# A change to a kernel

A Trainium2 kernel in raw Bass. Each change is traced through the code before it is run; then its result is given, and at the end why.

## The inputs

From the reference program:

~~~python
kernel_name = 'mk_xattn_seq_d1_seqx_r4_36b155'
~~~

The reference program's inputs, by name, type and shape:

~~~text
x: float32 [1, 2048, 256]
ctx_768: float32 [1, 1601, 192]
L0_xattn_Wq1: float32 [256, 1024]
L0_xattn_Wk1: float32 [256, 1024]
L0_xattn_Wv1: float32 [256, 1024]
L0_xattn_Wo1: float32 [1024, 256]
L0_xattn_bo1: float32 [256]
L0_xattn_Wq2: float32 [256, 1024]
L0_xattn_Wk2: float32 [192, 1024]
L0_xattn_Wv2: float32 [192, 1024]
L0_xattn_Wo2: float32 [1024, 256]
L0_xattn_bo2: float32 [256]
L0_xattn_Wp: float32 [256, 2048]
L0_xattn_bp: float32 [2048]
L0_xattn_Wf: float32 [1024, 256]
L0_xattn_bf: float32 [256]
L0_xattn_g1: float32 [256]
L0_xattn_b1: float32 [256]
L0_xattn_g2: float32 [256]
L0_xattn_b2: float32 [256]
L0_xattn_g3: float32 [256]
L0_xattn_b3: float32 [256]
~~~

## The kernel

This version passes the check below. Parts that the changes do not touch are left out, as marked.

~~~python
from contextlib import ExitStack
import concourse.bass as bass
from concourse import mybir
FP32 = mybir.dt.float32
FP32R = mybir.dt.float32r
ALU = mybir.AluOpType
ACT = mybir.ActivationFunctionType
AX = mybir.AxisListType
P = 128
HALF = P // 2
BANK = 512
TOKENS, DIM, CTX_TOKENS, CTX_DIM = 2048, 256, 1601, 192
HEADS, HEAD_DIM = 16, 64
# ... lines 14 to 17 left out
DIM_TILES = DIM // P
TOKEN_TILES = TOKENS // P
CHUNKS = TOKENS // BANK
PAIRS = HEADS // 2
UNITS = PAIRS * CHUNKS
PERIOD = 2 * CHUNKS
Q_TILES = BANK // P
MAX_TILES = 2 * Q_TILES * 4
# ... lines 26 to 28 left out
FF_TILES = FF // P
class Unit:
    def __init__(self, u, i=None):
        self.u, self.i = u, i
        self.chunk = u % CHUNKS
        self.parity = u % 2
        self.pair_parity = (u // CHUNKS) % 2
        self.first = u == 0 and i is None
        self.has_next = i is not None or u < UNITS - 1
        self.has_next_pair = i is not None or u < UNITS - CHUNKS
    def at(self, value, per_period):
        return value if self.i is None else self.i * per_period + value
def units(eng):
    yield Unit(0)
    loops = (UNITS - 1) // PERIOD
    with eng.Fori(0, loops) as i:
        for u in range(1, PERIOD + 1):
            yield Unit(u, i)
    for u in range(1 + loops * PERIOD, UNITS):
        yield Unit(u)
class Attention:
    def __init__(self, name, keys, key_chunks, max_chunks, key_rows, slots, max_steps, dve_adds):
        self.name, self.keys = name, keys
        self.steps = -(-keys // P)
        self.tile_keys = [min(P, keys - t * P) for t in range(self.steps)]
        self.key_chunks = key_chunks
# ... lines 55 to 59 left out
        self.max_at = {t: [] for t in range(self.steps)}
# ... lines 61 to 66 left out
        self.number, n = {}, 0
# ... lines 68 to 78 left out
        self.period_jobs = self.number[PERIOD + 1, "q"] - self.number[1, "q"]
        self.all_jobs = n
    def jobs_at(self, unit, t):
        names = []
        for slot, name in self.slots:
            if slot == t:
                if name in ("q", "row0", "row1") and not unit.has_next:
                    continue
                if name in ("kv0", "kv1"):
                    if not unit.has_next_pair:
                        continue
                    which = 2 * (unit.chunk % 2) + int(name[2])
                    name = ("k" if unit.chunk < 2 else "v") + str(which)
                if name in ("sum", "y0", "y1") and unit.first:
                    continue
                names.append(name)
        return names
    def job(self, unit, name):
        return unit.at(self.number[unit.u, name], self.period_jobs)
    def step(self, unit, t):
        return unit.at(unit.u * self.steps + t, PERIOD * self.steps)
    def adder(self, unit, t):
        back = 0 if t >= 0 else 1
        s = t + back * self.steps
        for kind, adds in (("dve", self.dve_adds), ("pool", self.pool_adds)):
            for n, group in enumerate(adds):
                if s in group:
                    return kind, unit.at((unit.u - back) * len(adds) + n + 1, PERIOD * len(adds))
def wait(eng, sem, value):
    if not isinstance(value, int) or value > 0:
        eng.wait_ge(sem, value)
def xattn_block(nc, x, ctx_768, Wq1, Wk1, Wv1, Wo1, bo1, Wq2, Wk2, Wv2, Wo2, bo2, Wp, bp, Wf, bf,
# ... lines 111 to 123 stand in the diff
    x_dram = x.rearrange("b (t p) d -> p (b t) d", p=P)
    out_dram = out.rearrange("b (t p) d -> p (b t) d", p=P)
    ctx_rows = ctx_768.rearrange("b t d -> (b t) d")
    wq_dram = [w.rearrange("(c p) n -> p c n", p=P) for w in (Wq1, Wq2)]
    wo_dram = [w.rearrange("(r p) n -> p r n", p=P) for w in (Wo1, Wo2)]
    ctx = ExitStack()
    with ctx:
        def sb(name, shape, dtype=FP32, stack=ctx):
            return stack.enter_context(nc.sbuf_tensor(name, shape, dtype))
        def sem(name):
            return ctx.enter_context(nc.semaphore(name))
        x_sb = sb("x_sb", [P, TOKEN_TILES, DIM])
        xn_t = sb("xn_t", [P, DIM_TILES, TOKENS])
        ctx_t = sb("ctx_t", [P, 2, CTX_TOKENS])
        q_hi = [[sb(f"q_hi{b}{a}", [P, BANK], FP32R) for a in range(2)] for b in range(2)]
        q_lo = [[sb(f"q_lo{b}{a}", [HALF + 1, BANK], FP32R) for a in range(2)] for b in range(2)]
        v_sb = sb("v_sb", [P, 2, TOKEN_TILES, P])
        probs = sb("probs", [P, RING, 2, BANK])
        pool_sum = sb("pool_sum", [P, 2, BANK])
        dve_sum = sb("dve_sum", [P, 2, 2, BANK])
        w_q = [[sb(f"w_q{l}{b}", [P, DIM_TILES, P]) for b in range(2)] for l in range(2)]
        w_k = [[sb(f"w_k{l}{b}", [P, DIM_TILES, P]) for b in range(2)] for l in range(2)]
        w_v = [[sb(f"w_v{l}{b}", [P, DIM_TILES, P]) for b in range(2)] for l in range(2)]
        w_o = [[sb(f"w_o{l}{b}", [P, DIM]) for b in range(2)] for l in range(2)]
        o_raw = sb("o_raw", [P, 2, BANK])
        o_norm = sb("o_norm", [P, BANK])
# ... lines 150 to 155 stand in the diff
        eps_col = sb("eps_col", [P, 1])
        gains = sb("gains", [P, 3, DIM_TILES])
        shifts = sb("shifts", [P, 3, DIM_TILES])
        bias_b = sb("bias_b", [P, 3, DIM])
        bp_sb = sb("bp_sb", [P, 2 * FF_TILES])
        stats = sb("stats", [P, TOKEN_TILES, 6])
        moments = sb("moments", [P, TOKEN_TILES, 2])
        std = sb("std", [P, TOKEN_TILES])
        rstd = sb("rstd", [P, TOKEN_TILES])
        attn_memory = ExitStack()
        k_hi_lo = [[sb(f"k_hi_lo{b}{a}", [P, TOKENS], FP32R, attn_memory) for a in range(2)] for b in range(2)]
        k_hi_one = [[sb(f"k_hi_one{b}{a}", [HALF + 1, TOKENS], FP32R, attn_memory) for a in range(2)]
                    for b in range(2)]
        attn_memory.close()
        w_p = sb("w_p", [P, DIM_TILES, 2 * FF])
        w_f = sb("w_f", [P, FF_TILES, DIM])
        gelu_sb = sb("gelu_sb", [P, 2, BANK])
        hidden = sb("hidden", [P, FF_TILES, BANK])
        xn_stage = probs[:, :, :, :].rearrange("p r a n -> p (r a n)").rearrange("p (t d) -> p t d", d=DIM)
        ctx_stage = v_sb[:, :, :, :].rearrange("p b t n -> p (b t n)")[:, 0:CTX_TILES * CTX_DIM].rearrange(
# ... lines 176 to 185 stand in the diff
        ff_loaded = sem("ff_loaded")
        qkv_loaded = [[sem(f"qkv_loaded{l}{b}") for b in range(2)] for l in range(2)]
        wo_loaded = [[sem(f"wo_loaded{l}{b}") for b in range(2)] for l in range(2)]
# ... lines 189 to 200 left out
        ctx_ready = sem("ctx_ready")
        bias_added = sem("bias_added")
        scores_ready = [sem(f"scores_ready{l}") for l in range(2)]
        probs_ready = [sem(f"probs_ready{l}") for l in range(2)]
        values_used = [sem(f"values_used{l}") for l in range(2)]
        max_tile_ready = [sem(f"max_tile_ready{l}") for l in range(2)]
        max_tile_taken = [sem(f"max_tile_taken{l}") for l in range(2)]
# ... lines 208 to 213 stand in the diff
        sums_merged = [sem(f"sums_merged{l}") for l in range(2)]
        out_copied = [sem(f"out_copied{l}") for l in range(2)]
        out_normed = [sem(f"out_normed{l}") for l in range(2)]
# ... lines 217 to 221 left out
        result_ready = sem("result_ready")
        out_stored = sem("out_stored")
        QKV_DMAS = [3, 5]
# ... lines 225 to 230 stand in the diff
            def load_qkv(l, b, cols):
                s = qkv_loaded[l][b]
                sp.dma_start(w_q[l][b][:, :, :], wq_dram[l][:, :, cols]).then_inc(s, 16)
                for w, dram in ((w_k, (Wk1, Wk2)[l]), (w_v, (Wv1, Wv2)[l])):
                    if l == 0:
                        sp.dma_start(w[l][b][:, :, :],
                                     dram.rearrange("(c p) n -> p c n", p=P)[:, :, cols]).then_inc(s, 16)
                    else:
                        for c, rows in enumerate(cross_attn.key_rows):
                            sp.dma_start(w[l][b][0:rows, c, :], dram[c * P:c * P + rows, cols]).then_inc(s, 16)
            for g in range(4):
                sp.dma_start(x_sb[:, 4 * g:4 * g + 4, :], x_dram[:, 4 * g:4 * g + 4, :]).then_inc(x_loaded[g], 16)
            for n, (g, b) in enumerate(((g1, b1), (g2, b2), (g3, b3))):
                sp.dma_start(gains[:, n, :], g.rearrange("(c p) -> p c", p=P), allow_slow_non_contiguous=True).then_inc(vec_loaded, 16)
                sp.dma_start(shifts[:, n, :], b.rearrange("(c p) -> p c", p=P), allow_slow_non_contiguous=True).then_inc(vec_loaded, 16)
            for n, b in enumerate((bo1, bo2, bf)):
                sp.dma_start(bias_b[:, n, :], b.partition_broadcast(P)).then_inc(vec_loaded, 16)
            sp.dma_start(bp_sb[:, :], bp.rearrange("(f p) -> p f", p=P), allow_slow_non_contiguous=True).then_inc(vec_loaded, 16)
            load_qkv(0, 0, slice(0, P))
            full = (CTX_TILES - 1) * P
            sp.dma_start(ctx_stage[:, 0:CTX_TILES - 1, :],
                         ctx_rows[0:full, :].rearrange("(t p) d -> p t d", p=P)).then_inc(ctx_loaded, 16)
            sp.dma_start(ctx_stage[0:CTX_LAST, CTX_TILES - 1, :], ctx_rows[full:CTX_TOKENS, :]).then_inc(ctx_loaded, 16)
            load_qkv(0, 1, slice(P, 2 * P))
            for l in range(2):
                for b in range(2):
# ... lines 257 to 273 stand in the diff
            with sp.Fori(0, CHUNKS) as q:
                sp.wait_ge(result_ready, q * 2 + 2)
                sp.dma_start(out_dram[:, bass.ds(q * 4, 4), :], x_sb[:, bass.ds(q * 4, 4), :]).then_inc(out_stored, 16)
            sp.wait_ge(out_stored, 16 * CHUNKS)
        @block.gpsimd
        def _(pool):
            nc.gpsimd.memset(ident[:, :], 0.0).then_inc(ident_zeroed, 1)
            pool.wait_ge(ident_zeroed, 1)
            nc.gpsimd.affine_select(out=ident[:, :], in_=ident[:, :], compare_op=ALU.not_equal, fill=1.0,
# ... lines 283 to 290 left out
            def attention(l, A):
                for unit in units(pool):
                    for n, group in enumerate(A.pool_adds):
                        s = group[-1]
                        rows = A.tile_keys[s]
                        slots = [(unit.u * A.steps + t) % RING for t in group]
                        if n == 0 and not unit.first:
                            pool.wait_ge(sums_merged[l], unit.at(unit.u, PERIOD))
                        if n > 0:
                            pool.wait_ge(pool_added[l], unit.at(unit.u * len(A.pool_adds) + n,
                                                                PERIOD * len(A.pool_adds)))
                        pool.wait_ge(probs_ready[l], unit.at(2 * (unit.u * A.steps + s) + 2, 2 * PERIOD * A.steps))
                        first = probs[0:rows, slots[0], :, :] if n == 0 else pool_sum[0:rows, :, :]
                        nc.gpsimd.tensor_tensor(pool_sum[0:rows, :, :], first, probs[0:rows, slots[-1], :, :],
                                                ALU.add).then_inc(pool_added[l], 1)
            add_bias(0)
            attention(0, self_attn)
            add_bias(1)
            attention(1, cross_attn)
            add_bias(2)
        @block.tensor
        def _(pe):
            def layer_norm(n):
                if n == 0:
                    pe.wait_ge(ident_ready, 1)
                for g in range(4):
                    for c in range(DIM_TILES):
                        k = 2 * g + c
# ... lines 319 to 325 stand in the diff
                pe.wait_ge(ctx_loaded, 32)
                for g in range(4):
                    for c, rows in enumerate(cross_attn.key_rows):
                        k = 2 * g + c
                        pe.wait_ge(xn_ready, 8)
                        wait(pe, ctx_ready, k - 3)
# ... lines 332 to 338 stand in the diff
                src = xn_t if l == 0 else ctx_t
                def scores(unit, t):
                    m = A.tile_keys[t]
# ... lines 342 to 357 stand in the diff
                    pe.wait_ge(probs_ready[l], unit.at(2 * (unit.u * A.steps + t) + 2, 2 * PERIOD * A.steps))
                    if t == 0 and not unit.first:
                        pe.wait_ge(out_copied[l], unit.at(unit.u, PERIOD))
                    for a in range(2):
                        last = nc.tensor.matmul(out_bank[a * HALF:(a + 1) * HALF, :],
                                                v_sb[0:m, unit.pair_parity, t, a * HALF:(a + 1) * HALF],
                                                probs[0:m, slot, a, :], start=(t == 0), stop=(t == A.steps - 1))
                    last.then_inc(values_used[l], 1)
                def max_tile(unit, n):
# ... lines 367 to 382 stand in the diff
                        chunk = nxt % CHUNKS
                        for c in range(DIM_TILES):
                            last = nc.tensor.matmul(work[:, :], w_q[l][(nxt // CHUNKS) % 2][:, c, :],
                                                    xn_t[:, c, chunk * BANK:(chunk + 1) * BANK],
                                                    start=(c == 0), stop=(c == DIM_TILES - 1))
                    elif name[0] == "k":
                        if name == "k0":
                            pe.wait_ge(qkv_loaded[l][pair % 2],
                                       unit.at(16 * QKV_DMAS[l] * (pair // 2 + 1), 16 * QKV_DMAS[l]))
                        start, width = A.key_chunks[int(name[1])]
                        for c, rows in enumerate(A.key_rows):
                            last = nc.tensor.matmul(work[:, 0:width], w_k[l][pair % 2][0:rows, c, :],
                                                    src[0:rows, c, start:start + width],
                                                    start=(c == 0), stop=(c == DIM_TILES - 1))
                    elif name[0] == "v":
                        for t in range(4 * int(name[1]), min(4 * int(name[1]) + 4, A.steps)):
                            m = A.tile_keys[t]
                            for c, rows in enumerate(A.key_rows):
                                last = nc.tensor.matmul(work[0:m, (t % 4) * P:(t % 4 + 1) * P],
# ... lines 402 to 404 left out
                    elif name == "sum":
                        pe.wait_ge(sums_merged[l], unit.at(unit.u, PERIOD))
                        prev = (unit.u - 1) % 2
                        for a in range(2):
                            last = nc.tensor.matmul(work[a * HALF:(a + 1) * HALF, :], ones[:, 0:HALF],
                                                    dve_sum[:, prev, a, :], start=True, stop=True)
                    elif name[0] == "y":
                        prev_pair = (unit.u - 1) // CHUNKS
                        if name == "y0":
                            pe.wait_ge(out_normed[l], unit.at(unit.u, PERIOD))
                            if (unit.u - 1) % CHUNKS == 0:
                                pe.wait_ge(wo_loaded[l][prev_pair % 2], unit.at(16 * (prev_pair // 2 + 1), 16))
                        for k in range(2):
                            i = 2 * int(name[1]) + k
                            last = nc.tensor.matmul(work[:, k * DIM:(k + 1) * DIM], o_norm[:, i * P:(i + 1) * P],
                                                    w_o[l][prev_pair % 2][:, :], start=True, stop=True)
# ... lines 421 to 429 stand in the diff
                if l == 0:
                    pe.wait_ge(ctx_ready, 8)
                    pe.wait_ge(key_ones, 4)
                pe.wait_ge(consts_set, 1)
                for name in ("k0", "k1", "k2", "k3", "q", "v0", "v1", "v2", "v3"):
                    job(before, name)
                for n in range(MAX_TILES):
                    max_tile(before, n)
                job(before, "row0")
# ... lines 439 to 454 stand in the diff
                    job(after, name)
            layer_norm(0)
            turn_context()
            attention(0, self_attn)
            layer_norm(1)
            attention(1, cross_attn)
            layer_norm(2)
            pe.wait_ge(xn_ready, 24)
# ... lines 463 to 469 stand in the diff
                            last = nc.tensor.matmul(dst[:, :], w_p[:, c, col:col + P],
                                                    xn_t[:, c, bass.ds(q * BANK, BANK)],
                                                    start=(c == 0), stop=(c == DIM_TILES - 1))
                        last.then_inc(s, 1)
                for j in range(2):
                    wait(pe, result_ready, q * 2 + (j - 1))
                    pe.wait_ge(hidden_done, q * FF_TILES + FF_TILES)
                    for k in range(2):
                        i = 2 * j + k
                        for f in range(FF_TILES):
                            last = nc.tensor.matmul(max_banks[j][:, k * DIM:(k + 1) * DIM],
                                                    hidden[:, f, i * P:(i + 1) * P], w_f[:, f, :],
                                                    start=(f == 0), stop=(f == FF_TILES - 1))
                    last.then_inc(down_ready, 1)
            feed_forward(0)
            with pe.Fori(1, CHUNKS) as q:
                feed_forward(q)
        @block.scalar
        def _(act):
            def layer_norm(n):
# ... lines 490 to 494 left out
                if n == 0:
                    act.wait_ge(vec_loaded, 160)
                for g in range(4):
# ... lines 498 to 504 stand in the diff
                for g in range(4):
                    for c, rows in enumerate(cross_attn.key_rows):
                        k = 2 * g + c
# ... lines 508 to 514 stand in the diff
                    slot = (unit.u * A.steps + t) % RING
                    for a in range(2):
                        act.wait_ge(scores_ready[l], unit.at(2 * (unit.u * A.steps + t) + a + 1,
                                                             2 * PERIOD * A.steps))
                        if a == 0 and not (unit.first and t < RING):
# ... lines 520 to 546 stand in the diff
                        tiles = min(4, A.steps - t0)
                        m = A.tile_keys[t0]
                        nc.scalar.copy(v_sb[0:m, pair_parity, t0:t0 + tiles, :],
# ... lines 550 to 557 stand in the diff
                for unit in units(act):
                    for t in range(A.steps):
# ... lines 560 to 565 stand in the diff
            for b in range(2):
                for a in range(2):
                    for n in range(TOKENS // BANK):
                        last = nc.scalar.copy(k_hi_one[b][a][HALF:HALF + 1, n * BANK:(n + 1) * BANK], one_row[:, :])
                    last.then_inc(key_ones, 1)
            attention(0, self_attn)
            layer_norm(1)
            attention(1, cross_attn)
            layer_norm(2)
            def gelu(q):
# ... lines 576 to 582 stand in the diff
                gelu(q)
        @block.vector
        def _(dve):
# ... lines 586 to 588 left out
            def layer_norm(n):
                if n > 0:
                    dve.wait_ge(work_taken[n - 1], layers[n - 1].all_jobs)
# ... lines 592 to 599 left out
                for g in range(4):
                    dve.wait_ge(std_done, 4 * n + g + 1)
                    nc.vector.reciprocal(rstd[:, 4 * g:4 * g + 4], std[:, 4 * g:4 * g + 4]).then_inc(rstd_done, 1)
# ... lines 603 to 606 left out
            def attention(l, A):
                def take_max(unit, n):
                    nxt = unit.u + 1
# ... lines 610 to 616 stand in the diff
                        heads = slice(a * Q_TILES, (a + 1) * Q_TILES)
                        nc.vector.tensor_reduce(query_max[:, heads], part_max[:, heads, :], AX.X,
                                                ALU.max).then_inc(head_max_ready[l], 1)
                def add_probs(unit, n):
                    group = A.dve_adds[n]
                    s = group[-1]
                    rows = A.tile_keys[s]
                    slots = [(unit.u * A.steps + t) % RING for t in group]
                    sums = dve_sum[0:rows, unit.parity, :, :]
                    dve.wait_ge(probs_ready[l], unit.at(2 * (unit.u * A.steps + s) + 2, 2 * PERIOD * A.steps))
                    if n > 0:
                        dve.wait_ge(dve_added[l], unit.at(unit.u * len(A.dve_adds) + n, PERIOD * len(A.dve_adds)))
# ... lines 629 to 637 stand in the diff
                    dve.wait_ge(dve_added[l], unit.at(unit.u * len(A.dve_adds), PERIOD * len(A.dve_adds)))
# ... lines 639 to 644 stand in the diff
                        for a in range(2):
                            if name == "q":
                                hi = q_hi[nxt % 2][a][0:HALF, :]
                                lo, width = q_lo[nxt % 2][a][0:HALF, :], BANK
                            else:
                                start, width = A.key_chunks[int(name[1])]
                                both = k_hi_lo[pair_parity][a]
                                hi, lo = both[0:HALF, start:start + width], both[HALF:P, start:start + width]
                            last = nc.vector.tensor_tensor(lo, work[a * HALF:(a + 1) * HALF, 0:width],
                                                           hi.bitcast(FP32), ALU.subtract)
# ... lines 655 to 661 stand in the diff
                                                ALU.mult).then_inc(out_normed[l], 1)
                    elif name[0] == "y":
                        t = 4 * ((unit.u - 1) % CHUNKS) + 2 * int(name[1])
                        rows = x_sb[:, t:t + 2, :]
# ... lines 666 to 697 stand in the diff
            attention(1, cross_attn)
            layer_norm(2)
            def feed_forward(q):
                for f in range(FF_TILES):
# ... lines 702 to 708 stand in the diff
                    dve.wait_ge(down_ready, q * 2 + (j + 1))
                    rows = x_sb[:, bass.ds(q * 4 + 2 * j, 2), :]
                    nc.vector.tensor_tensor(rows, rows, max_banks[j][:, :].rearrange("p (t d) -> p t d", d=DIM),
# ... lines 712 to 714 left out
            with dve.Fori(1, CHUNKS) as q:
# ... lines 716 to 735 left out
~~~

## The check

Each version is built for the chip and then run in the instruction-level simulator with its race detector on. The run must end, and the outputs must be finite and agree with the reference within bounds. A version can fail by a data race, a semaphore race, a deadlock, NaN or inf, wrong values, a read of memory that it has not written, or a refusal by the build. The simulator fills memory that was never written with NaN and refuses most reads of bytes that still belong to an earlier tile. The race detector takes semaphore waits and drains, with what follows from them, as order. Queue order serves between TensorE's matmuls and transposes, except in the row-tile case below; on another engine it does not order a compute instruction's write after an earlier compute instruction's read, whatever the distance. It also counts as data races, when nothing orders them, two engines on one PSUM bank and 32-partition quadrant, reads included; two matmuls from different row tiles of one tiling mode into one bank and quadrant; and two Pool instructions in which different Q7 cores both read or both write the same 16 partitions, the cores being counted from each operand's start partition. A wait on an engine's compute instruction covers its earlier compute instructions. Most reads of SBUF or PSUM bytes last written under another tensor's name are refused, padding included.

## Change 1, to the kernel above

~~~diff
--- before.py
+++ after.py
@@ -111,13 +111,13 @@
                 g1, b1, g2, b2, g3, b3, out):
     self_attn = Attention(
         "self", TOKENS, [(BANK * j, BANK) for j in range(4)], [(BANK * j, BANK) for j in range(4)], [P, P],
-        [(0, "q"), (2, "kv0"), (4, "sum"), (6, "y0"), (7, "y1"), (9, "kv1"), (10, "row0"), (15, "row1")],
+        [(0, "q"), (2, "kv0"), (4, "sum"), (7, "y0"), (8, "y1"), (10, "kv1"), (12, "row0"), (14, "row1")],
         (3, 14), [(0, 1), (6,), (11,)])
     width = -(-CTX_TOKENS // 8) * 2
     cross_attn = Attention(
         "cross", CTX_TOKENS, [(BANK * j, min(BANK, CTX_TOKENS - BANK * j)) for j in range(4)],
         [(min(j * (width - 2), CTX_TOKENS - width), width) for j in range(4)], [P, CTX_DIM - P],
-        [(0, "q"), (2, "kv0"), (4, "sum"), (6, "y0"), (7, "y1"), (8, "kv1"), (9, "row0"), (12, "row1")],
+        [(0, "q"), (2, "kv0"), (4, "sum"), (7, "y0"), (8, "y1"), (9, "kv1"), (10, "row0"), (11, "row1")],
         (3, 11), [(0, 1), (5,), (9,)])
     assert cross_attn.max_chunks[-1][0] + width == CTX_TOKENS
     layers = [self_attn, cross_attn]
@@ -150,6 +150,7 @@
         sum_recip = sb("sum_recip", [P, BANK])
         part_max = sb("part_max", [P, 2 * Q_TILES, 4])
         query_max = sb("query_max", [P, 2 * Q_TILES])
+        max_rows = [sb(f"max_rows{a}", [Q_TILES, P], FP32R) for a in range(2)]
         ident = sb("ident", [P, P])
         ones = sb("ones", [P, P])
         one_row = sb("one_row", [1, BANK])
@@ -176,10 +177,11 @@
             "p (t d) -> p t d", d=CTX_DIM)
         def bank(name):
             return ctx.enter_context(nc.psum_tensor(name, [P, BANK], FP32))
-        score_banks = [bank(f"scores{n}") for n in range(4)]
-        max_banks = [bank(f"max_scores{n}") for n in range(2)]
+        score_banks = [bank(f"scores{n}") for n in range(2)]
+        max_banks = [bank(f"max_scores{n}") for n in range(4)]
         out_bank = bank("attn_out")
-        work = bank("work")
+        work_bank = bank("work")
+        four_banks = [work_bank, out_bank] + score_banks
         x_loaded = [sem(f"x_loaded{g}") for g in range(4)]
         ctx_loaded = sem("ctx_loaded")
         vec_loaded = sem("vec_loaded")
@@ -208,6 +210,9 @@
         head_max_ready = [sem(f"head_max_ready{l}") for l in range(2)]
         work_ready = [sem(f"work_ready{l}") for l in range(2)]
         work_taken = [sem(f"work_taken{l}") for l in range(2)]
+        queries_doubled = [sem(f"queries_doubled{l}") for l in range(2)]
+        keys_doubled = [sem(f"keys_doubled{l}") for l in range(2)]
+        rows_placed = [[sem(f"rows_placed{l}{a}") for a in range(2)] for l in range(2)]
         hi_ready = [sem(f"hi_ready{l}") for l in range(2)]
         pool_added = [sem(f"pool_added{l}") for l in range(2)]
         dve_added = [sem(f"dve_added{l}") for l in range(2)]
@@ -225,6 +230,8 @@
         SPLITS = PERIOD + 8
         def split_number(A, unit_u, name):
             return sum(1 for (u, n), k in A.number.items() if n[0] in "qk" and k < A.number[unit_u, name])
+        def job_bank(A, unit, name):
+            return four_banks[A.number[-1, name] % 4] if unit.u < 0 and name[0] != "r" else work_bank
         block = ctx.enter_context(nc.Block())
         @block.sync
         def _(sp):
@@ -257,17 +264,45 @@
                     sp.dma_start(w_o[l][b][:, :], wo_dram[l][:, b, :]).then_inc(wo_loaded[l][b], 16)
             for b in range(2):
                 load_qkv(1, b, slice(b * P, b * P + P))
+            def attention(l, A):
+                def job(unit, name):
+                    nxt = unit.u + 1
+                    if name == "q":
+                        sp.wait_ge(hi_ready[l], unit.at(split_number(A, unit.u, name) + 1, SPLITS))
+                        for a in range(2):
+                            q = q_hi[nxt % 2][a]
+                            sp.dma_start(q[HALF:P, :].bitcast(FP32), q[0:HALF, :].bitcast(FP32)).then_inc(queries_doubled[l], 16)
+                    elif name[0] == "k":
+                        sp.wait_ge(hi_ready[l], unit.at(split_number(A, unit.u, name) + 1, SPLITS))
+                        start, width = A.key_chunks[int(name[1])]
+                        b = (unit.u // CHUNKS + 1) % 2
+                        for a in range(2):
+                            sp.dma_start(k_hi_one[b][a][0:HALF, start:start + width].bitcast(FP32),
+                                         k_hi_lo[b][a][0:HALF, start:start + width].bitcast(FP32)).then_inc(keys_doubled[l], 16)
+                    elif name[:3] == "row":
+                        a = int(name[3])
+                        sp.wait_ge(work_taken[l], A.job(unit, name) + 1)
+                        for i in range(Q_TILES):
+                            sp.dma_start(q_lo[nxt % 2][a][HALF:HALF + 1, i * P:(i + 1) * P].bitcast(FP32),
+                                         max_rows[a][i:i + 1, :].bitcast(FP32)).then_inc(rows_placed[l][a], 16)
+                before = Unit(-1)
+                for name in ("k0", "k1", "k2", "k3", "q", "row0", "row1"):
+                    job(before, name)
+                for unit in units(sp):
+                    for t in range(A.steps):
+                        for name in A.jobs_at(unit, t):
+                            job(unit, name)
+                            if name == "q" and unit.chunk == 2 and unit.u // CHUNKS + 2 < PAIRS:
+                                sp.wait_ge(work_ready[l], A.job(unit, "q") + 1)
+                                b = unit.pair_parity
+                                load_qkv(l, b, bass.ds(unit.at((unit.u // CHUNKS + 2) * P, 2 * P), P))
+                            if name == "y1" and unit.chunk == 0 and unit.u >= CHUNKS and unit.has_next_pair:
+                                sp.wait_ge(work_ready[l], A.job(unit, "y1") + 1)
+                                pair = unit.u // CHUNKS + 1
+                                sp.dma_start(w_o[l][pair % 2][:, :], wo_dram[l][:, bass.ds(unit.at(pair, 2), 1), :]
+                                             .rearrange("p r n -> p (r n)")).then_inc(wo_loaded[l][pair % 2], 16)
             for l, A in enumerate(layers):
-                with sp.Fori(0, (PAIRS - 2) // 2) as i:
-                    for k in range(2):
-                        used = Unit(CHUNKS * k + 2, i)
-                        sp.wait_ge(work_ready[l], A.job(used, "q") + 1)
-                        col = i * (2 * P) + (2 + k) * P
-                        load_qkv(l, k, bass.ds(col, P))
-                        used = Unit(CHUNKS * (k + 1), i)
-                        sp.wait_ge(work_ready[l], A.job(used, "y1") + 1)
-                        sp.dma_start(w_o[l][k][:, :], wo_dram[l][:, bass.ds(i * 2 + (2 + k), 1), :].rearrange(
-                            "p r n -> p (r n)")).then_inc(wo_loaded[l][k], 16)
+                attention(l, A)
             sp.wait_ge(scores_ready[1], 2 * UNITS * cross_attn.steps)
             sp.dma_start(w_p[:, :, :], Wp.rearrange("(c p) n -> p c n", p=P)).then_inc(ff_loaded, 16)
             sp.dma_start(w_f[:, :, :], Wf.rearrange("(f p) n -> p f n", p=P)).then_inc(ff_loaded, 16)
@@ -319,7 +354,7 @@
                         wait(pe, xn_ready, 8 * n + k - 3 if k > 3 else 0)
                         for j in range(4):
                             pe.wait_ge(normalised, TOKEN_TILES * n + 4 * g + j + 1)
-                            last = nc.tensor.transpose(score_banks[k % 4][:, j * P:(j + 1) * P],
+                            last = nc.tensor.transpose(four_banks[k % 4][:, j * P:(j + 1) * P],
                                                        xn_stage[:, 4 * g + j, c * P:(c + 1) * P], ident[:, :])
                         last.then_inc(xn_turned, 1)
             def turn_context():
@@ -332,7 +367,7 @@
                         for t in range(4 * g, min(4 * g + 4, CTX_TILES)):
                             m = cross_attn.tile_keys[t]
                             last = nc.tensor.transpose(
-                                score_banks[k % 4][0:rows, (t - 4 * g) * P:(t - 4 * g) * P + m],
+                                four_banks[k % 4][0:rows, (t - 4 * g) * P:(t - 4 * g) * P + m],
                                 ctx_stage[0:m, t, c * P:c * P + rows], ident[0:m, 0:m])
                         last.then_inc(ctx_turned, 1)
             def attention(l, A):
@@ -342,16 +377,18 @@
                     cols = slice(t * P, t * P + m)
                     for a in range(2):
                         k_both, k_one = k_hi_lo[unit.pair_parity][a], k_hi_one[unit.pair_parity][a]
-                        dst = score_banks[2 * ((unit.u * A.steps + t) % 2) + a][0:m, :]
-                        if not (unit.first and t < 2):
-                            pe.wait_ge(probs_ready[l], unit.at(2 * (unit.u * A.steps + t - 2) + a + 1,
+                        dst = score_banks[a][0:m, :]
+                        if not (unit.first and t == 0):
+                            pe.wait_ge(probs_ready[l], unit.at(2 * (unit.u * A.steps + t - 1) + a + 1,
                                                                2 * PERIOD * A.steps))
+                        nc.tensor.matmul(dst, k_both[:, cols], q_hi[unit.parity][a][:, :], start=True, stop=False)
                         if t == 0:
-                            before = unit.u - 1
-                            pe.wait_ge(work_taken[l], unit.at(A.number[before, f"row{a}"] + 1, A.period_jobs))
-                        nc.tensor.matmul(dst, k_both[:, cols], q_hi[unit.parity][a][:, :], start=True, stop=False)
+                            pe.wait_ge(rows_placed[l][a], unit.at(64 * (unit.u + 1), 64 * PERIOD))
+                            if unit.chunk == 0 and a == 0:
+                                pe.wait_ge(keys_doubled[l], unit.at(128 * (unit.u // CHUNKS + 1), 256))
                         nc.tensor.matmul(dst, k_one[:, cols], q_lo[unit.parity][a][:, :],
                                          start=False, stop=True).then_inc(scores_ready[l], 1)
+                        yield
                 def weighted_values(unit, t):
                     m = A.tile_keys[t]
                     slot = (unit.u * A.steps + t) % RING
@@ -367,16 +404,22 @@
                     nxt = unit.u + 1
                     a, i, kc = n // 16, n // 4 % 4, n % 4
                     start, width = A.max_chunks[kc]
-                    dst = max_banks[n % 2][:, 0:width]
-                    if not (unit.u == -1 and n < 2):
-                        pe.wait_ge(max_tile_taken[l], unit.at(MAX_TILES * nxt + n - 1, PERIOD * MAX_TILES))
+                    dst = max_banks[n % 4][:, 0:width]
+                    if not (unit.u == -1 and n < 4):
+                        pe.wait_ge(max_tile_taken[l], unit.at(MAX_TILES * nxt + n - 3, PERIOD * MAX_TILES))
                     if n == 0:
                         pe.wait_ge(work_taken[l], A.job(unit, "q") + 1)
+                        pe.wait_ge(queries_doubled[l], unit.at(32 * (nxt + 1), 32 * PERIOD))
                     nc.tensor.matmul(dst, q_hi[nxt % 2][a][:, i * P:(i + 1) * P],
                                      k_hi_lo[(nxt // CHUNKS) % 2][a][:, start:start + width],
                                      start=True, stop=True).then_inc(max_tile_ready[l], 1)
                 def job(unit, name):
-                    wait(pe, work_taken[l], A.job(unit, name))
+                    n = A.job(unit, name)
+                    work = job_bank(A, unit, name)
+                    if unit.u < 0 and name[0] != "r":
+                        wait(pe, work_taken[l], n - 3 if name[0] in "kq" else max(n - 3, A.number[-1, "v0"]))
+                    else:
+                        wait(pe, work_taken[l], n)
                     nxt = unit.u + 1
                     pair = (unit.u // CHUNKS + 1)
                     if name == "q":
@@ -421,9 +464,8 @@
                     else:
                         a = int(name[3])
                         pe.wait_ge(head_max_ready[l], unit.at(2 * nxt + a + 1, 2 * PERIOD))
-                        for i in range(Q_TILES):
-                            j = a * Q_TILES + i
-                            last = nc.tensor.transpose(work[0:1, i * P:(i + 1) * P], query_max[:, j:j + 1], ident[:, :])
+                        last = nc.tensor.transpose(work[0:Q_TILES, 0:P],
+                                                   query_max[:, a * Q_TILES:(a + 1) * Q_TILES], ident[:, :])
                     last.then_inc(work_ready[l], 1)
                 before = Unit(-1)
                 pe.wait_ge(xn_ready, 8 * (l + 1))
@@ -439,16 +481,18 @@
                 job(before, "row1")
                 for unit in units(pe):
                     for t in range(A.steps):
-                        scores(unit, t)
-                        if unit.has_next:
-                            for n in A.max_at[t]:
-                                max_tile(unit, n)
+                        tiles = list(A.max_at[t]) if unit.has_next else []
+                        for _ in scores(unit, t):
+                            if tiles:
+                                max_tile(unit, tiles.pop(0))
                         for name in A.jobs_at(unit, t):
                             job(unit, name)
                         if t > 0:
                             weighted_values(unit, t - 1)
                         elif not unit.first:
                             weighted_values(Unit(unit.u - 1, unit.i), A.steps - 1)
+                        for n in tiles:
+                            max_tile(unit, n)
                 weighted_values(unit, A.steps - 1)
                 after = Unit(UNITS)
                 for name in ("sum", "y0", "y1"):
@@ -463,7 +507,7 @@
             pe.wait_ge(ff_loaded, 32)
             def feed_forward(q):
                 for f in range(FF_TILES):
-                    gate, up = score_banks[2 * (f % 2)], score_banks[2 * (f % 2) + 1]
+                    gate, up = four_banks[2 * (f % 2)], four_banks[2 * (f % 2) + 1]
                     wait(pe, hidden_done, q * FF_TILES + (f - 1))
                     for dst, col, s in ((gate, FF + f * P, gate_ready), (up, f * P, up_ready)):
                         for c in range(DIM_TILES):
@@ -498,7 +542,7 @@
                     for c in range(DIM_TILES):
                         k = 2 * g + c
                         act.wait_ge(xn_turned, 8 * n + k + 1)
-                        nc.scalar.activation(xn_t[:, c, g * BANK:(g + 1) * BANK], score_banks[k % 4][:, :],
+                        nc.scalar.activation(xn_t[:, c, g * BANK:(g + 1) * BANK], four_banks[k % 4][:, :],
                                              ACT.Identity, bias=shifts[:, n, c:c + 1],
                                              scale=gains[:, n, c:c + 1]).then_inc(xn_ready, 1)
             def take_context():
@@ -508,7 +552,7 @@
                         width = min(BANK, CTX_TOKENS - g * BANK)
                         act.wait_ge(ctx_turned, k + 1)
                         nc.scalar.copy(ctx_t[0:rows, c, g * BANK:g * BANK + width],
-                                       score_banks[k % 4][0:rows, 0:width]).then_inc(ctx_ready, 1)
+                                       four_banks[k % 4][0:rows, 0:width]).then_inc(ctx_ready, 1)
             def attention(l, A):
                 def exp(unit, t):
                     m = A.tile_keys[t]
@@ -520,27 +564,26 @@
                             act.wait_ge(values_used[l], unit.at(unit.u * A.steps + t - RING + 1, PERIOD * A.steps))
                             kind, adds = A.adder(unit, t - RING)
                             act.wait_ge({"dve": dve_added, "pool": pool_added}[kind][l], adds)
-                        src = score_banks[2 * ((unit.u * A.steps + t) % 2) + a][0:m, :]
+                        src = score_banks[a][0:m, :]
                         nc.scalar.activation(probs[0:m, slot, a, :], src, ACT.Exp,
                                              scale=SCALE).then_inc(probs_ready[l], 1)
                 def job(unit, name):
                     if name[0] not in "qkvr":
                         return
                     act.wait_ge(work_ready[l], A.job(unit, name) + 1)
+                    work = job_bank(A, unit, name)
                     nxt = unit.u + 1
                     pair_parity = (unit.u // CHUNKS + 1) % 2
                     if name == "q":
                         for a in range(2):
                             src = work[a * HALF:(a + 1) * HALF, :]
-                            nc.scalar.copy(q_hi[nxt % 2][a][0:HALF, :], src)
-                            last = nc.scalar.copy(q_hi[nxt % 2][a][HALF:P, :], src)
+                            last = nc.scalar.copy(q_hi[nxt % 2][a][0:HALF, :], src)
                         last.then_inc(hi_ready[l], 1)
                     elif name[0] == "k":
                         start, width = A.key_chunks[int(name[1])]
                         for a in range(2):
                             src = work[a * HALF:(a + 1) * HALF, 0:width]
-                            nc.scalar.copy(k_hi_lo[pair_parity][a][0:HALF, start:start + width], src)
-                            last = nc.scalar.copy(k_hi_one[pair_parity][a][0:HALF, start:start + width], src)
+                            last = nc.scalar.copy(k_hi_lo[pair_parity][a][0:HALF, start:start + width], src)
                         last.then_inc(hi_ready[l], 1)
                     elif name[0] == "v":
                         t0 = 4 * int(name[1])
@@ -550,8 +593,11 @@
                                        work[0:m, 0:tiles * P].rearrange("p (t n) -> p t n", n=P)
                                        ).then_inc(work_taken[l], 1)
                     else:
-                        nc.scalar.mul(q_lo[nxt % 2][int(name[3])][HALF:HALF + 1, :], work[0:1, :],
+                        nc.scalar.mul(max_rows[int(name[3])][:, :], work[0:Q_TILES, 0:P],
                                       -1.0).then_inc(work_taken[l], 1)
+                def copy_out(unit):
+                    act.wait_ge(values_used[l], unit.at(unit.u * A.steps, PERIOD * A.steps))
+                    nc.scalar.copy(o_raw[:, (unit.u - 1) % 2, :], out_bank[:, :]).then_inc(out_copied[l], 1)
                 before = Unit(-1)
                 for name in ("k0", "k1", "k2", "k3", "q", "v0", "v1", "v2", "v3", "row0", "row1"):
                     job(before, name)
@@ -560,6 +606,9 @@
                         exp(unit, t)
                         for name in A.jobs_at(unit, t):
                             job(unit, name)
+                        if t == 0 and not unit.first:
+                            copy_out(unit)
+                copy_out(Unit(UNITS))
             layer_norm(0)
             take_context()
             act.wait_ge(consts_set, 1)
@@ -576,7 +625,7 @@
                 for f in range(FF_TILES):
                     wait(act, gate_ready, q * FF_TILES + (f + 1))
                     wait(act, hidden_done, q * FF_TILES + (f - 1))
-                    nc.scalar.activation(gelu_sb[:, f % 2, :], score_banks[2 * (f % 2)][:, :], ACT.Gelu,
+                    nc.scalar.activation(gelu_sb[:, f % 2, :], four_banks[2 * (f % 2)][:, :], ACT.Gelu,
                                          bias=bp_sb[:, FF_TILES + f:FF_TILES + f + 1]).then_inc(gelu_done, 1)
             gelu(0)
             with act.Fori(1, CHUNKS) as q:
@@ -610,7 +659,7 @@
                     a, j, kc = n // 16, n // 4, n % 4
                     width = A.max_chunks[kc][1]
                     dve.wait_ge(max_tile_ready[l], unit.at(MAX_TILES * nxt + n + 1, PERIOD * MAX_TILES))
-                    nc.vector.tensor_reduce(part_max[:, j, kc:kc + 1], max_banks[n % 2][:, 0:width], AX.X,
+                    nc.vector.tensor_reduce(part_max[:, j, kc:kc + 1], max_banks[n % 4][:, 0:width], AX.X,
                                             ALU.max).then_inc(max_tile_taken[l], 1)
                     if n % 16 == 15:
                         dve.wait_ge(max_tile_taken[l], unit.at(MAX_TILES * nxt + n + 1, PERIOD * MAX_TILES))
@@ -629,9 +678,6 @@
                     first = probs[0:rows, slots[0], :, :] if n == 0 else sums
                     nc.vector.tensor_tensor(sums, first, probs[0:rows, slots[-1], :, :],
                                             ALU.add).then_inc(dve_added[l], 1)
-                def copy_out(unit):
-                    dve.wait_ge(values_used[l], unit.at(unit.u * A.steps, PERIOD * A.steps))
-                    nc.vector.tensor_copy(o_raw[:, (unit.u - 1) % 2, :], out_bank[:, :]).then_inc(out_copied[l], 1)
                 def merge_sums(unit):
                     sums = dve_sum[:, (unit.u - 1) % 2, :, :]
                     dve.wait_ge(pool_added[l], unit.at(unit.u * len(A.pool_adds), PERIOD * len(A.pool_adds)))
@@ -639,6 +685,7 @@
                     nc.vector.tensor_tensor(sums, sums, pool_sum[:, :, :], ALU.add).then_inc(sums_merged[l], 1)
                 def job(unit, name):
                     nxt = unit.u + 1
+                    work = job_bank(A, unit, name)
                     if name[0] in "qk":
                         pair_parity = (unit.u // CHUNKS + 1) % 2
                         dve.wait_ge(hi_ready[l], unit.at(split_number(A, unit.u, name) + 1, SPLITS))
@@ -655,7 +702,12 @@
                         last.then_inc(work_taken[l], 1)
                     elif name == "sum":
                         dve.wait_ge(work_ready[l], A.job(unit, name) + 1)
-                        nc.vector.reciprocal(sum_recip[:, :], work[:, :]).then_inc(work_taken[l], 1)
+                        for part in range(4):
+                            cols = slice(part * P, (part + 1) * P)
+                            last = nc.vector.reciprocal(sum_recip[:, cols], work[:, cols])
+                            if part < 3:
+                                yield
+                        last.then_inc(work_taken[l], 1)
                         dve.wait_ge(work_taken[l], A.job(unit, name) + 1)
                         dve.wait_ge(out_copied[l], unit.at(unit.u, PERIOD))
                         nc.vector.tensor_tensor(o_norm[:, :], o_raw[:, (unit.u - 1) % 2, :], sum_recip[:, :],
@@ -666,32 +718,36 @@
                         dve.wait_ge(work_ready[l], A.job(unit, name) + 1)
                         nc.vector.tensor_tensor(rows, rows, work[:, :].rearrange("p (t d) -> p t d", d=DIM),
                                                 ALU.add).then_inc(work_taken[l], 1)
+                def jobs(unit, t):
+                    for name in A.jobs_at(unit, t):
+                        yield from job(unit, name)
+                def finish(parts):
+                    for _ in parts:
+                        pass
                 before = Unit(-1)
                 for name in ("k0", "k1", "k2", "k3", "q"):
-                    job(before, name)
+                    finish(job(before, name))
                 for n in range(MAX_TILES):
                     take_max(before, n)
                 for unit in units(dve):
                     if unit.u == 0:
                         dve.wait_ge(bias_added, 4 * l + 4)
                     for t in range(A.steps):
-                        if t == 0 and not unit.first:
-                            copy_out(unit)
-                        if unit.has_next:
-                            for n in A.max_at[t]:
-                                take_max(unit, n)
+                        tiles = list(A.max_at[t]) if unit.has_next else []
                         if t == 3 and not unit.first:
                             merge_sums(unit)
-                        for name in A.jobs_at(unit, t):
-                            job(unit, name)
+                        for _ in jobs(unit, t):
+                            if tiles:
+                                take_max(unit, tiles.pop(0))
+                        for n in tiles:
+                            take_max(unit, n)
                         for n, group in enumerate(A.dve_adds):
                             if group[-1] == t - 1:
                                 add_probs(unit, n)
                 after = Unit(UNITS)
-                copy_out(after)
                 merge_sums(after)
                 for name in ("sum", "y0", "y1"):
-                    job(after, name)
+                    finish(job(after, name))
             layer_norm(0)
             attention(0, self_attn)
             layer_norm(1)
@@ -702,7 +758,7 @@
                     dve.wait_ge(up_ready, q * FF_TILES + (f + 1))
                     dve.wait_ge(gelu_done, q * FF_TILES + (f + 1))
                     wait(dve, down_ready, q * 2)
-                    nc.vector.scalar_tensor_tensor(hidden[:, f, :], score_banks[2 * (f % 2) + 1][:, :],
+                    nc.vector.scalar_tensor_tensor(hidden[:, f, :], four_banks[2 * (f % 2) + 1][:, :],
                                                    bp_sb[:, f:f + 1], gelu_sb[:, f % 2, :], ALU.add,
                                                    ALU.mult).then_inc(hidden_done, 1)
                 for j in range(2):
~~~

### Trace

1. Hunks in order.
 - Slot tables: y0/y1, kv1, row0 and row1 move (self row0 12, row1 14; cross 10, 11).
 - New `max_rows[a]` [4,128] FP32R.
 - PSUM: 2 score banks, 4 max banks, out, work; `four_banks` = work, out, s0, s1.
 - New semaphores `queries_doubled`, `keys_doubled`, `rows_placed`; `job_bank`.
 - SP `attention`: DMAs copy q and k halves, place max rows, and reload weights.
 - layer_norm, turn_context and feed_forward move to `four_banks`.
 - PE scores: single-buffered, a generator with new waits. max_tile rotates over 4 banks. Prologue jobs rotate. Rows use one transpose. Tiles interleave.
 - ACT: fewer copies, `max_rows` write, `copy_out` moved in.
 - DVE: `copy_out` gone, reciprocal in four parts, jobs before tiles.

2. Space. PSUM is 2+4+1+1 = 8 banks, exactly full. In SBUF `max_rows` adds 2 x 512 = 1024 B. `xn_stage` over `probs` (16 x 256 = RING x 1024) gives RING = 4. The permanent tensors come to about 139.7 KB and the four `k_hi_lo` plus four `k_hi_one` to 65,536 B, so roughly 205,300 B against about 212,800 usable. The gap exceeds 5 KiB. Eight more semaphores are a small share of the 256 on the core, of which some are reserved.

3. Prologue rotation. The numbering lines are left out; with the printed order k0..k3, q, v0..v3, row0, row1 as 0..10, banks are work, out, s0, s1, work, out, s0, s1, work. PE waits `n - 3` for k and q: q (4) waits 1, so k0 is taken. Could an ACT v increment stand in for a missing DVE one? v jobs wait `max(n - 3, A.number[-1, "v0"])` = 5, so all DVE increments precede any v issue. v3 (8) needs q out of work, which is count 5. row0 waits 9. That also frees s0, s1 and out before unit 0's unguarded first scores and first values.

4. Score banks. The wait is `2 * (unit.u * A.steps + t - 1) + a + 1`: unit 0, t=1, a=0 gives 1, exactly exp(0,a=0). Unit 1, t=0, self gives 2*15+a+1 = 31 or 32, the previous unit's last step. Bank reuse is closed by these values.

5. The wait on `work_taken` for row{a} is removed from scores. What did it cover? The -max row in q_lo, and earlier q/k splits. The row now comes by DMA: SP waits `A.job(unit, name) + 1`, issues four DMAs, and PE waits `64 * (unit.u + 1)`: unit 0 64, unit 1 128, unit 8 in trip 0 576. Row DMAs for u+1 start at t=12 of unit u, after that unit's t=0 wait, so no later DMA can fill the count early; the Trainium skill's DMA page warns of that mixing when DMAs share a semaphore. The q split was taken before max_tile 0, whose wait is still present.

6. `queries_doubled`: two DMAs, 32 per unit; max_tile 0 waits 32 for nxt 0, 64 for nxt 1. The first score matmul reads all 128 rows of q_hi, but PE already waited there a unit earlier. `keys_doubled`: 4 chunks x 2 x 16 = 128 per pair; unit 4 waits 256, unit 8+8i waits 384+256i. Next-pair k0 is issued at t=2 of chunk 0, behind that wait. The wait sits before the first k_one matmul, the first reader.

7. Reuse under DMA. Could ACT overwrite q_hi[0:HALF] while the old DMA reads it? PE waited `queries_doubled` for that buffer, then issued a later q; ACT waits that `work_ready`. k_hi_lo follows likewise through `keys_doubled`, and `max_rows` through `rows_placed` then the next row's `work_ready`. The q_lo row's old reader is unit u-1, finished on PE before row work in unit u. Both DMA sides are bitcast to FP32, so no cast is asked of SP's queue. Each row piece is one 512 B run.

8. SP weight reloads. `q` at chunk 2 in loop units u=2, 6 gives pairs 2+2i and 3+2i; i runs 0..2, so pairs 2..7. Units 26 and 30 fail `< PAIRS`. Output weights: u=4 and u=8 give pairs 2, 3 (+2i), slots 0, 1; unit 28 fails has_next_pair. These equal the removed loop's loads, each behind the matching `work_ready`.

9. Max tiles. Tile n waits count `MAX_TILES*nxt + n - 3`, meaning n-4 is taken; unit -1, n=4 waits 1. DVE reads `max_banks[n % 4]`. The distribution into steps is in left-out lines; with max_steps (3,14) and (3,11) as half-open ranges the last tiles fall at steps 13 and 10, before row1 at 14 and 11.

10. Is there a cycle now that DVE takes jobs before tiles? Self t=7: PE issues at most two tiles, needing tiles of earlier steps, then y0; DVE has drained those steps, so it gets y0. Further tiles x+2, x+3 need x-2, x-1, also earlier. At t=4 DVE may wait for a third tile inside "sum"; PE issues it after values(3), needing exp(3), which needs adder(-1), not the sum. Exp(10) needs the DVE add of step 6, done at DVE t=7. Exp(15) needs step 11, added at t=12. Pool's first add waits `sums_merged`, made at the head of t=3. No cycle appears.

11. `copy_out` on ACT runs after exp(u,0) and q, waiting `values_used`; PE issues values(u-1,last) in that same step, after q. PE's next write to out_bank waits `out_copied`, at t=1. The o_raw slot's old reader, a DVE multiply, is ordered through `out_normed`, PE's y0 and later `scores_ready`. The final `copy_out(Unit(UNITS))` precedes the DVE "sum", which waits for it.

12. Reciprocal parts: only the last part increments `work_taken`, and DVE then waits on it, which covers the earlier parts. The previous read of sum_recip is ordered by `out_normed`, then PE, then `work_ready`. PE reuses work only after that increment.

13. Row transpose: a [128,4] input gives work[0:4,0:128]; ACT reads exactly that region. Partition 0 start on both is legal. row0's j order, a*4+i, matches the DMA columns i*P.

14. Phase changes. layer_norm(1) writes work/out after `normalised`, itself behind `all_jobs` taken; the y jobs imply out was copied. Attention 1 starts after xn_ready 16, so ACT has read all four banks. feed_forward waits xn_ready 24. w_p is loaded over key memory after all scores, and the key DMAs were waited for earlier.

15. Weighing: no fault follows from the printed lines. The riskiest access is the second score matmul reading rows that came by DMA, closed by `pe.wait_ge(rows_placed[l][a], ...)` and the `keys_doubled` wait. What remains open is the hidden tile spread and any builder view of FP32R bytes written by DMA. The forecast is a pass.

Verdict before the run: it passes the check (chance of passing: 77 in 100).

### Result

The version passed the check.

## Why change 1 passed

A near version failed with a semaphore race:

~~~text
SemaphoreRace: Activation (I-12299) increments semaphore 143:work_taken0 from 5 to 6 and is not ordered after PE (I-2593)'s wait for it >= 3, which can be met by DVE (I-17635) (incremented it to 3) and also by this update: on hardware the wait may pass after either.
~~~

From that version to this one:

~~~diff
--- before.py
+++ after.py
@@ -232,5 +232,5 @@
             return sum(1 for (u, n), k in A.number.items() if n[0] in "qk" and k < A.number[unit_u, name])
         def job_bank(A, unit, name):
-            return four_banks[A.number[-1, name] % 4] if unit.u < 0 else work_bank
+            return four_banks[A.number[-1, name] % 4] if unit.u < 0 and name[0] != "r" else work_bank
         block = ctx.enter_context(nc.Block())
         @block.sync
@@ -417,5 +417,8 @@
                     n = A.job(unit, name)
                     work = job_bank(A, unit, name)
-                    wait(pe, work_taken[l], n - 3 if unit.u < 0 else n)
+                    if unit.u < 0 and name[0] != "r":
+                        wait(pe, work_taken[l], n - 3 if name[0] in "kq" else max(n - 3, A.number[-1, "v0"]))
+                    else:
+                        wait(pe, work_taken[l], n)
                     nxt = unit.u + 1
                     pair = (unit.u // CHUNKS + 1)
~~~

The most fragile place is the prologue rotation, where DVE (for k0 to k3 and q) and ACT (for v0 to v3) both increment `work_taken` while PE waits only for a count.

In the near version every prologue job waits `n - 3`. In the printed job order v0 is number 5 and v1 is number 6, so v0 waits 2 and v1 waits 3. PE has therefore issued v0 while DVE may still owe its third increment. ACT's increment for v0 is ordered neither after PE's wait nor after DVE's third increment, so v1's `>= 3` could be met by k0, k1 and v0.

The message says this: PE's wait for `>= 3` can be met by DVE's increment to 3 and also by Activation's from 5 to 6. That the pair is v1's wait and v0's copy is likely; the message does not name the jobs.

`max(n - 3, A.number[-1, "v0"])` closes it. All v jobs wait 5, so all DVE increments precede any ACT one. The rule comes from the message and the check's statement.

The fix also keeps rows in `work_bank` with a wait of `n`, so row0 waits 9. By `job_bank`, the near version would put row0 and row1 in out and s0. What that alone does is not run.

On a chip. No chip run of this version is shown, and a pass in the simulator leaves that open.

The trace in hindsight. The forecast was right. Step 3 decided it: it asked "Could an ACT v increment stand in for a missing DVE one?" and closed it with the count 5, which the near version's message bears out. Recounted, q waits 1, v0 to v3 wait 5, row0 waits 9. With `FF_TILES`, whose value is left out, taken as 8, step 2's sum comes to 139,676 + 65,536 = 205,212 B, in line with its rough figure. Step 3 rested on left-out numbering, which the message's 5 to 6 fits; steps 9 and 10 rested on the left-out tile spread. The pass settles, for the simulator, the doubt over that spread and over the builder's view of FP32R bytes written by DMA.

To carry over. When a rotation loosens a wait on a semaphore that two engines increment, check for each count whether the second engine's increment can arrive before the last of the first engine's increments that the wait counts. If it can, the count does not say which job finished.
